# Long-convolution cross mixer with skip term and routed plus shared experts

A Trainium2 kernel in raw Bass, and a series of changes to it. Each change is traced through the code, then its result is given.

The kernel loops over four groups of channels: the Pool engine forms outer products, the tensor engine applies Toeplitz filters as matmuls, and the vector engine finishes the mix, normalises it and routes each token to experts. Each fp32 operand of the convolution, gate and expert matmuls is split into an fp16 high part, written by the scalar engine, and an fp16 low part, written by the vector engine, and each such product sums three partial products. A shared expert fills GATE and UP, is gated through `silu` and `hm`, and gives the base rows that the sync queue stores to `out`. Afterwards 39 tiles of 128 routed tokens are gathered from `xf_dram`, run through their expert and accumulated into `out` by indirect DMA, with four `ids` slots and two buffers each for `xg` and `yg`. Every engine runs its own instruction stream, and counting semaphores order the buffers between them.

## The inputs

The reference program's inputs, by name, type and shape:

~~~text
x: float32 [8, 256, 512]
fside_S2_0: float32 [256]
ctx_2048: float32 [8, 256, 512]
L0_xattn_k: float32 [32, 512]
L0_ffn_gate_w: float32 [8, 512]
L0_ffn_shared_wg: float32 [704, 512]
L0_ffn_shared_wu: float32 [704, 512]
L0_ffn_shared_wd: float32 [512, 704]
L0_ffn_exp_wg: float32 [8, 352, 512]
L0_ffn_exp_wu: float32 [8, 352, 512]
L0_ffn_exp_wd: float32 [8, 512, 352]
~~~

## The kernel

This version passes the check below. Parts that the changes do not touch are left out, as marked.

~~~python
from contextlib import ExitStack
import concourse.bass as bass
from concourse import mybir
ALU = mybir.AluOpType
ACT = mybir.ActivationFunctionType
AX_X = mybir.AxisListType.X
F32 = mybir.dt.float32
F16 = mybir.dt.float16
I32 = mybir.dt.int32
U32 = mybir.dt.uint32
P = 128
B, S, L = 8, 256, 512
NH = 8
H = S // NH
LB = L // P
HG = 8
G = H // HG
RG = HG * NH
TG = B * RG
Q = TG // P
T = B * S
COLS = B * NH * NH
E = 8
FF = 352
FK = -(-FF // P)
SFF = 704
SM = -(-SFF // P)
SFP = SM * P
SH_GU = LB * 2 * SFP
SH_W = SH_GU + SM * L
SH_PIECE = 1024
SH_PIECES = SH_W // SH_PIECE
EX_W = 2 * LB * FF + FK * L
EX_PARTS = 4
EX_PIECE = EX_W // EX_PARTS
TILES = 2 * T // P + E - 1
TROWS = E * T + E * P
RING = 4
EPS = 1e-5
ROUTE_SCALE = 2.5
WS = 256.0
SLOTS = -(-TILES // RING) * RING
CONST_W = 4 * P + 20 + SLOTS + Q
KREV = L + P
def xattn_moe(nc, x, ctx_in, skip, krev, gate_w, shared_w, expert_w, consts, table0, zeros, out):
# ... lines 46 to 49 left out
    xf_dram = nc.dram_tensor("normed_tokens", [T + P, L], F32).ap()
    xf_rows = xf_dram[0:T, :].rearrange("(b g r) l -> g b r l", b=B, g=G)
    table = nc.dram_tensor("pair_table", [TROWS, 2], I32).ap()
    with ExitStack() as stack:
        def sb(name, shape, dt):
            return stack.enter_context(nc.sbuf_tensor(name, shape, dt))
        def sem(name):
            return stack.enter_context(nc.semaphore(name))
        ps = stack.enter_context(nc.psum_tensor("banks", [P, 8, 512], F32))
        arena = sb("arena", [P, E * EX_W], F32)
        place = [0]
        def carve(words):
            place[0] += words
            return arena[:, place[0] - words:place[0]]
# ... lines 64 to 89 left out
        skipped = hm
        hTh = sb("hTh", [P, SM, TG], F16)
        hTl = sb("hTl", [P, SM, TG], F16)
        stage = [sb(f"stage{i}", [P, EX_PIECE], F32) for i in range(2)]
        con = sb("con", [P, CONST_W], F32)
        ident, block8, before, ones = (con[:, i * P:(i + 1) * P] for i in range(4))
        iota8 = con[:, 4 * P:4 * P + 8]
        minus_half = con[:, 4 * P + 8:4 * P + 12]
        first_row = con[:, 4 * P + 12:4 * P + 20]
        tile_no = con[0:1, 4 * P + 20:4 * P + 20 + SLOTS]
        row_base = con[:, 4 * P + 20 + SLOTS:CONST_W]
# ... lines 101 to 122 left out
        wtop = sb("wtop", [P, Q, 2], F32)
        next_row = sb("next_row", [P, E], F32)
        n_i = sb("n_i", [1, E], I32)
        n_f = sb("n_f", [1, E], F32)
# ... lines 127 to 132 left out
        tile_w = sb("tile_w", [1, SLOTS], I32)
        ids = [sb(f"ids{i}", [P, 2], I32) for i in range(RING)]
        xg = [mixT[:, i * L:(i + 1) * L] for i in range(2)]
        yg = [mixT[:, (2 + i) * L:(3 + i) * L] for i in range(2)]
# ... lines 137 to 144 left out
        init_done = sem("init_done")
        base_stored = sem("base_stored")
        xf_stored = sem("xf_stored")
        pairs_stored = sem("pairs_stored")
        ids_in = [sem(f"ids_in{i}") for i in range(RING)]
        gathered = [sem(f"gathered{i}") for i in range(2)]
        added = sem("added")
        kv_ready = sem("kv_ready")
        kvh_ready = sem("kvh_ready")
# ... lines 154 to 167 left out
        xf_ready = sem("xf_ready")
        xfT_ready = sem("xfT_ready")
        xfh_ready = sem("xfh_ready")
        xfl_ready = sem("xfl_ready")
        logit_ready = sem("logit_ready")
        score_ready = sem("score_ready")
        picked_ready = sem("picked_ready")
        rank_ready = sem("rank_ready")
        rank_used = sem("rank_used")
        pair_ready = sem("pair_ready")
        gu_ready = sem("gu_ready")
        silu_ready = sem("silu_ready")
        hm_done = sem("hm_done")
        hh_ready = sem("hh_ready")
        hl_ready = sem("hl_ready")
        down_ready = sem("down_ready")
        base_ready = sem("base_ready")
        piece_h = sem("piece_h")
        piece_l = sem("piece_l")
        gate_split_h = sem("gate_split_h")
        gate_split_l = sem("gate_split_l")
        tiles_ready = sem("tiles_ready")
        dve_step = sem("dve_step")
        pool_passed = sem("pool_passed")
        r_gu = sem("r_gu")
        r_silu = sem("r_silu")
        r_hm = sem("r_hm")
        r_xT = sem("r_xT")
        r_xh = sem("r_xh")
        r_xl = sem("r_xl")
        r_hT = sem("r_hT")
        r_hh = sem("r_hh")
        r_hl = sem("r_hl")
        r_down = sem("r_down")
        r_y = sem("r_y")
        bank = [ps[:, i, :] for i in range(8)]
        GATE, UP = bank[4], bank[5]
        def turns_of(name, g):
            if name == "prep":
                for q in range(Q):
                    yield tokT_done, 2 * (Q * g + q) + 1
                    yield tokT_done, 2 * (Q * g + q) + 2
                    yield skip_done, Q * g + q + 1
            elif name == "out":
                for q in range(Q):
                    yield x1_done, Q * g + q + 1
            elif name == "xf":
# ... lines 215 to 226 left out
        def turn_bank(name, g, k):
            n = sum(len(list(turns_of(*w))) for w in turn_order[:turn_order.index((name, g))])
            return bank[6 + (n + k) % 2]
        def backwards(v):
            return bass.AP(v.tensor, v.offset + L - 1, [v.ap[0], [-1, L]])
        def heads(v):
            return v.rearrange("p (a r) -> p a r", r=RG)
        block = stack.enter_context(nc.Block())
        @block.sync
        def _(sp):
            def load_filter(s, par):
                sp.dma_start(filt_raw[par], filters[bass.ds(s, 1), :, :].rearrange("o p l -> (o p) l")
                             ).then_inc(filt_in[par], 16)
            def next_filter(s, par):
                sp.wait_ge(kvl_ready, s - 1)
                load_filter(s, par)
            def load_tokens(g):
                for b2 in range(2):
                    rows = slice(b2 * RG, (b2 + 1) * RG)
                    sp.dma_start(ctx_tok[rows, :, :], ctx_rows[g].rearrange("(q t) r l -> t r q l", t=2)[b2]
                                 ).then_inc(tok_in[g], 16)
                    sp.dma_start(x_tok[g % 3][rows, :, :], x_rows[g].rearrange("(q t) r l -> t r q l", t=2)[b2]
                                 ).then_inc(tok_in[g], 16)
            def store(dst, src, done):
                for b2 in range(2):
                    sp.dma_start(dst.rearrange("(q t) r l -> t r q l", t=2)[b2],
                                 src[b2 * RG:(b2 + 1) * RG, :, :]).then_inc(done, 16)
            def load_shared(i, par):
                sp.dma_start(stage[par][:, 0:SH_PIECE], shared_w[:, bass.ds(i * SH_PIECE, SH_PIECE)]
                             ).then_inc(stage_in[par], 16)
            def next_shared(i, par):
                sp.wait_ge(piece_l, i - 1)
                load_shared(i, par)
            def load_expert(e):
                for c in range(EX_PARTS):
                    par = (SH_PIECES + c) % 2
                    sp.wait_ge(piece_l, SH_PIECES - 1 + e * EX_PARTS + c)
                    sp.dma_start(stage[par][:], expert_w[bass.ds(e, 1), :, c * EX_PIECE:(c + 1) * EX_PIECE]
                                 .rearrange("e p n -> (e p) n")).then_inc(stage_in[par], 16)
# ... lines 266 to 276 left out
            for g in range(G):
                s0 = g * HG
                if g < G - 1:
                    sp.wait_ge(skip_done, Q * (g + 1))
                    if g >= 2:
                        sp.wait_ge(base_stored, 32 * (g - 1))
                    load_tokens(g + 1)
                next_filter(s0 + 2, 0)
                if g == 0:
                    next_shared(2, 0)
                else:
                    sp.wait_ge(xf_ready, Q * g)
                    store(xf_rows[g - 1], normed, xf_stored)
                pairs = 3 if g < G - 1 else 2
                with sp.Fori(0, pairs) as j:
                    for u in range(2):
                        next_filter(s0 + 3 + 2 * j + u, (1 + u) % 2)
# ... lines 294 to 296 left out
                if g > 0:
                    sp.wait_ge(base_ready, Q * g)
                    store(out_rows[g - 1], x_tok[(g - 1) % 3], base_stored)
            sp.wait_ge(xf_ready, Q * G)
            store(xf_rows[G - 1], normed, xf_stored)
            with sp.Fori(0, E - 1) as e:
                load_expert(e)
            sp.wait_ge(base_ready, Q * G)
            store(out_rows[G - 1], x_tok[(G - 1) % 3], base_stored)
            load_expert(E - 1)
            def load_ids(t, slot):
                r = sp.value_load(tile_row[0:1, bass.ds(t, 1)], min_val=0, max_val=TROWS - P)
                sp.dma_start(ids[slot][:], table[bass.ds(r, P), :]).then_inc(ids_in[slot], 16)
            sp.wait_ge(tiles_ready, 1)
            sp.wait_ge(pairs_stored, 16 * G * Q * 2)
            for t in range(RING):
                load_ids(t, t)
            with sp.Fori(0, TILES // RING - 1) as j:
                for u in range(RING):
                    sp.wait_ge(added, 16 * (j * RING + u + 1))
                    load_ids(RING + j * RING + u, u)
            for t in range(TILES // RING * RING, TILES):
                sp.wait_ge(added, 16 * (t - RING + 1))
                load_ids(t, t % RING)
            sp.wait_ge(base_stored, 32 * G)
            sp.wait_ge(xf_stored, 32 * G)
            sp.wait_ge(init_done, 48)
            sp.wait_ge(added, 16 * TILES)
        @block.gpsimd
        def _(pool):
            def outer(s, h, g, par):
                v = heads(vT[g % 2])[:, :, bass.ds(h * NH, NH)]
                c = heads(cT[g % 2])[:, :, bass.ds(h * NH, NH)]
                shape = [P, LB * B, NH, NH]
                nc.gpsimd.tensor_tensor(kv[par].rearrange("p (a i j) -> p a i j", i=NH, j=NH),
                                        v[:, :, :, None].to_broadcast(shape), c[:, :, None, :].to_broadcast(shape),
                                        ALU.mult).then_inc(kv_ready, 1)
            def inverse_root(n):
                pool.wait_ge(var_ready, n + 1)
                nc.gpsimd.tensor_tensor(rstd[:], var_eps[:], minus_half, ALU.pow).then_inc(rstd_ready, 1)
            def store_pairs(g):
                pool.wait_ge(pair_ready, g + 1)
                for q in range(Q):
                    for k in range(2):
                        nc.gpsimd.indirect_dma_start(
                            out=table, out_offset=bass.IndirectOffsetOnAxis(ap=row[:, q, k:k + 1], axis=0),
                            in_=pair[:, q, k, :], in_offset=None).then_inc(pairs_stored, 16)
            pool.wait_ge(const_in, 48)
            inverse_root(0)
            pool.wait_ge(tokT_done, 2 * Q)
            outer(0, 0, 0, 0)
            pool.wait_ge(init_done, 48)
            for g in range(G):
                s0 = g * HG
                if g == 0:
                    outer(s0 + 1, 1, g, 1)
                else:
                    pool.wait_ge(kvl_ready, s0)
                    outer(s0 + 1, 1, g, 1)
                if g < G - 1:
                    inverse_root(2 * g + 1)
                with pool.Fori(0, 3) as j:
                    for u in range(2):
                        pool.wait_ge(kvl_ready, s0 + 2 * j + u + 1)
                        outer(s0 + 2 + 2 * j + u, 2 + 2 * j + u, g, u)
                if g < G - 1:
                    pool.wait_ge(tokT_done, 2 * Q * (g + 2))
                    pool.wait_ge(kvl_ready, s0 + HG - 1)
                    outer(s0 + HG, 0, g + 1, 0)
                inverse_root(2 * g + 2 if g < G - 1 else 2 * G - 1)
                if g > 0:
                    store_pairs(g - 1)
            store_pairs(G - 1)
            def gather(slot, par, n):
                pool.wait_ge(ids_in[slot], 16 * n)
                pool.sem_inc(pool_passed, 1)
                pool.wait_ge(xf_stored, 32 * G)
                nc.gpsimd.indirect_dma_start(
                    out=xg[par], out_offset=None, in_=xf_dram,
                    in_offset=bass.IndirectOffsetOnAxis(ap=ids[slot][:, 0:1], axis=0)).then_inc(gathered[par], 16)
            def add_tile(t, slot, par):
                pool.wait_ge(r_y, t + 1)
                if not isinstance(t, int) or t > 0:
                    pool.wait_ge(added, 16 * t)
                pool.sem_inc(pool_passed, 1)
                pool.wait_ge(base_stored, 32 * G)
                nc.gpsimd.indirect_dma_start(
                    out=out, out_offset=bass.IndirectOffsetOnAxis(ap=ids[slot][:, 0:1], axis=0),
                    in_=yg[par], in_offset=None, compute_op=ALU.add).then_inc(added, 16)
            pool.wait_ge(outT_ready, Q * G)
            gather(0, 0, 1)
            gather(1, 1, 1)
            pool.wait_ge(r_xT, 1)
            gather(2, 0, 1)
            add_tile(0, 0, 0)
            with pool.Fori(0, (TILES - 3) // RING) as j:
                for u in range(1, RING + 1):
                    pool.wait_ge(r_xT, RING * j + u + 1)
                    gather((u + 2) % RING, u % 2, j + 1 + (u + 2) // RING)
                    add_tile(RING * j + u, u % RING, u % 2)
            for t in range(TILES - 2, TILES):
                add_tile(t, t % RING, t % 2)
        @block.tensor
        def _(pe):
            turn = [0]
            def take():
                k = turn[0]
                turn[0] += 1
                if k >= 2:
                    pe.wait_ge(*turn_read[k - 2])
                return bank[6 + k % 2]
            def split_products(dst, w, x, n):
                for k in range(n):
                    (wh, wl), (xh, xl) = w(k), x(k)
                    nc.tensor.matmul(dst, wh, xh, start=(k == 0), stop=False)
                    nc.tensor.matmul(dst, wh, xl, start=False, stop=False)
                    last = nc.tensor.matmul(dst, wl, xh, start=False, stop=(k == n - 1))
                return last
            def convolve(s, par, first=False):
                pe.wait_ge(kvl_ready, s + 1)
                for n in range(LB):
                    if not first:
                        pe.wait_ge(prod_done, LB * s - LB + 1 + n)
                    last = split_products(
                        bank[n],
                        lambda m: (fh[par][:, (n - m) * P:(n - m + 1) * P], fl[par][:, (n - m) * P:(n - m + 1) * P]),
                        lambda m: (kvh[par][:, m * COLS:(m + 1) * COLS], kvl[par][:, m * COLS:(m + 1) * COLS]), n + 1)
                    last.then_inc(conv_ready, 1)
            def transpose_tile(dst, src, done):
                for lb in range(LB):
                    last = nc.tensor.transpose(dst[:, lb * P:(lb + 1) * P], src(lb), ident)
                last.then_inc(done, 1)
            def prepare(g, q):
                if q == 0:
                    pe.wait_ge(tok_in[g], 64)
                transpose_tile(take(), lambda lb: ctx_tok[:, q, lb * P:(lb + 1) * P], tokT_ready)
                t = take()
                pe.wait_ge(v_ready, Q * g + q + 1)
                transpose_tile(t, lambda lb: normed[:, q, lb * P:(lb + 1) * P], tokT_ready)
                t = take()
                pe.wait_ge(skip_ready, Q * g + q + 1)
                nc.tensor.matmul(t, block8, skipped[:], start=True, stop=True).then_inc(skipsum_ready, 1)
            def mix_out(g):
                pe.wait_ge(mix_done, HG * (g + 1))
                for q in range(Q):
                    transpose_tile(take(), lambda lb: mixT[:, lb * TG + q * P:lb * TG + (q + 1) * P], outT_ready)
            def normed_out(g):
                for q in range(Q):
                    t = take()
                    pe.wait_ge(xf_ready, Q * g + q + 1)
                    transpose_tile(t, lambda lb: normed[:, q, lb * P:(lb + 1) * P], xfT_ready)
                t = take()
                pe.wait_ge(xfl_ready, Q * (g + 1))
                pe.wait_ge(gate_split_l, 1)
                for q in range(Q):
                    last = split_products(
                        t[:, q * E:(q + 1) * E],
                        lambda lb: (xfh[:, lb, q * P:(q + 1) * P], xfl[:, lb, q * P:(q + 1) * P]),
                        lambda lb: (gate_h[:, lb * E:(lb + 1) * E], gate_l[:, lb * E:(lb + 1) * E]), LB)
                last.then_inc(logit_ready, 1)
            def ranks(g):
                t = take()
                pe.wait_ge(picked_ready, g + 1)
                for q in range(Q + 1):
                    for k in range(q):
                        last = nc.tensor.matmul(t[:, q * E:(q + 1) * E], ones, picked[:, k, :],
                                                start=(k == 0), stop=(k == Q - 1))
                    if q < Q:
                        nc.tensor.matmul(t[:, q * E:(q + 1) * E], before, picked[:, q, :], start=(q == 0), stop=True)
                last.then_inc(rank_ready, 1)
            def gate_up(g, m):
                pe.wait_ge(hm_done, SM * g + m + 1)
                if g > 0:
                    pe.wait_ge(base_ready, Q * g)
                for half, dst in ((0, GATE), (1, UP)):
                    last = split_products(
                        dst,
                        lambda lb: (gu_h[:, bass.ds((2 * lb + half) * SFP + m * P, P)],
                                    gu_l[:, bass.ds((2 * lb + half) * SFP + m * P, P)]),
                        lambda lb: (xfh[:, lb, :], xfl[:, lb, :]), LB)
                last.then_inc(gu_ready, 1)
            def down(g, q):
                if q == 0:
                    pe.wait_ge(hl_ready, SM * (g + 1))
                if q >= 2:
                    pe.wait_ge(base_ready, Q * g + q - 1)
                last = split_products(
                    bank[4 + q % 2],
                    lambda k: (hTh[:, k, q * P:(q + 1) * P], hTl[:, k, q * P:(q + 1) * P]),
                    lambda k: (d_h[:, k * L:(k + 1) * L], d_l[:, k * L:(k + 1) * L]), SM)
                last.then_inc(down_ready, 1)
            pe.wait_ge(const_in, 48)
            for q in range(Q):
                prepare(0, q)
            for g in range(G):
# ... lines 492 to 495 left out
                if g > 0:
                    normed_out(g - 1)
                with pe.Fori(0, 3) as j:
                    for u in range(2):
                        convolve(s0 + 1 + 2 * j + u, (1 + u) % 2)
# ... lines 501 to 511 left out
            normed_out(G - 1)
            with pe.Fori(0, early_experts) as m:
                gate_up(G - 1, m)
            for m in range(early_experts, SM):
                gate_up(G - 1, m)
            ranks(G - 1)
            for q in range(Q):
                down(G - 1, q)
            def tile_in(t, par, n):
                pe.wait_ge(gathered[par], n)
                transpose_tile(bank[2], lambda lb: xg[par][:, lb * P:(lb + 1) * P], r_xT)
            def tile_gate_up(t, par, w):
                pe.wait_ge(r_xl, t + 1)
                for half in range(2):
                    last = split_products(
                        bank[half][:, 0:FF],
                        lambda lb: (xgh[par][:, lb * P:(lb + 1) * P], xgl[par][:, lb * P:(lb + 1) * P]),
                        lambda lb: (experts[:, bass.ds(w + (half * LB + lb) * FF, FF)],
                                    experts[:, bass.ds(w + EX_W + (half * LB + lb) * FF, FF)]), LB)
                last.then_inc(r_gu, 1)
            def tile_hidden(t):
                pe.wait_ge(r_hm, t + 1)
                for k in range(FK):
                    c = min(k * P, FF - P)
                    last = nc.tensor.transpose(bank[3][:, k * P:(k + 1) * P], hm[:, c:c + P], ident)
                last.then_inc(r_hT, 1)
            def tile_down(t, w):
                pe.wait_ge(r_hl, t + 1)
                if not isinstance(t, int) or t > 0:
                    pe.wait_ge(r_y, t)
                last = split_products(
                    bank[4],
                    lambda k: (hgh[:, k * P:(k + 1) * P], hgl[:, k * P:(k + 1) * P]),
                    lambda k: (experts[:, bass.ds(w + 2 * LB * FF + k * L, L)],
                               experts[:, bass.ds(w + EX_W + 2 * LB * FF + k * L, L)]), FK)
                last.then_inc(r_down, 1)
            def weights_of(t):
                return pe.value_load(tile_w[0:1, bass.ds(t, 1)], min_val=0, max_val=(E - 1) * 2 * EX_W)
            pe.wait_ge(tiles_ready, 1)
            pe.wait_ge(piece_l, SH_PIECES + E * EX_PARTS)
            pe.wait_ge(base_ready, Q * G)
            pe.wait_ge(prod_done, LB * H)
            tile_in(0, 0, 16)
            tile_gate_up(0, 0, weights_of(0))
            tile_in(1, 1, 16)
            tile_hidden(0)
            for t in range(1, RING + 1):
                tile_gate_up(t, t % 2, weights_of(t))
                tile_in(t + 1, (t + 1) % 2, 16 * ((t + 1) // 2 + 1))
                tile_down(t - 1, weights_of(t - 1))
                tile_hidden(t)
            with pe.Fori(1, (TILES - 3) // RING) as j:
                for u in range(1, RING + 1):
                    t = RING * j + u
                    tile_gate_up(t, u % 2, weights_of(t))
                    tile_in(t + 1, (u + 1) % 2, 32 * j + 16 * ((u + 1) // 2 + 1))
                    tile_down(t - 1, weights_of(t - 1))
                    tile_hidden(t)
            for t in range(TILES - 2, TILES):
                tile_gate_up(t, t % 2, weights_of(t))
                if t + 1 < TILES:
                    tile_in(t + 1, (t + 1) % 2, 16 * ((t + 1) // 2 + 1))
                tile_down(t - 1, weights_of(t - 1))
                tile_hidden(t)
            tile_down(TILES - 1, weights_of(TILES - 1))
        @block.scalar
        def _(act):
            def high_parts(s, par, n, reuse=True):
                act.wait_ge(filt_in[par], 16 * n)
                if reuse:
                    act.wait_ge(conv_ready, LB * s - LB)
                nc.scalar.activation(fh[par], backwards(filt_raw[par]), ACT.Copy, scale=WS)
                act.wait_ge(kv_ready, s + 1)
                nc.scalar.activation(kvh[par], kv[par], ACT.Copy).then_inc(kvh_ready, 1)
            def turned(g):
                if g >= 2:
                    act.wait_ge(mix_done, HG * (g - 1))
                for q in range(Q):
                    for k, dst in enumerate((cT[g % 2], vT[g % 2])):
                        act.wait_ge(tokT_ready, 2 * (Q * g + q) + k + 1)
                        nc.scalar.copy(dst.rearrange("p (a t) -> p a t", a=LB)[:, :, q * P:(q + 1) * P],
                                       turn_bank("prep", g, 3 * q + k).rearrange("p (a t) -> p a t", a=LB)
                                       ).then_inc(tokT_done, 1)
            def normed_high(g):
                if g > 0:
                    act.wait_ge(gu_ready, SM * g)
                for q in range(Q):
                    act.wait_ge(xfT_ready, Q * g + q + 1)
                    nc.scalar.copy(xfh[:, :, q * P:(q + 1) * P],
                                   turn_bank("xf", g, q).rearrange("p (a t) -> p a t", a=LB)).then_inc(xfh_ready, 1)
                act.wait_ge(logit_ready, g + 1)
                nc.scalar.activation(score[:], turn_bank("xf", g, Q)[:, 0:Q * E].rearrange("p (q e) -> p q e", e=E),
                                     ACT.Sigmoid, scale=1 / WS).then_inc(score_ready, 1)
            def gated(g, m):
                act.wait_ge(gu_ready, SM * g + m + 1)
                nc.scalar.activation(silu[:], GATE, ACT.Silu, scale=1 / WS).then_inc(silu_ready, 1)
                act.wait_ge(hm_done, SM * g + m + 2)
                if g > 0:
                    act.wait_ge(down_ready, Q * g)
                nc.scalar.copy(hTh[:, bass.ds(m, 1), :].rearrange("p o t -> p (o t)"), hm[:]).then_inc(hh_ready, 1)
            def piece(dst, par, n, width):
                act.wait_ge(stage_in[par], 16 * n)
                nc.scalar.activation(dst, stage[par][:, 0:width], ACT.Copy, scale=WS).then_inc(piece_h, 1)
            def expert(e):
                for c in range(EX_PARTS):
                    i = SH_PIECES + c
                    piece(experts[:, bass.ds(e * (2 * EX_W) + c * EX_PIECE, EX_PIECE)], i % 2,
                          i // 2 + 1 + e * (EX_PARTS // 2), EX_PIECE)
            act.wait_ge(const_in, 48)
            nc.scalar.activation(gate_h[:], gate_raw[:], ACT.Copy, scale=WS).then_inc(gate_split_h, 1)
            turned(0)
            high_parts(0, 0, 1, reuse=False)
            for g in range(G):
                s0 = g * HG
                high_parts(s0 + 1, 1, s0 // 2 + 1, reuse=(g > 0))
                if g == 0:
                    for i in range(3):
                        piece(d_h[:, i * SH_PIECE:(i + 1) * SH_PIECE], i % 2, i // 2 + 1, SH_PIECE)
                else:
                    normed_high(g - 1)
                with act.Fori(0, 3) as j:
                    for u in range(2):
                        high_parts(s0 + 2 + 2 * j + u, u, s0 // 2 + 2 + j)
# ... lines 635 to 641 left out
            normed_high(G - 1)
            act.wait_ge(mix_done, H)
            with act.Fori(0, early_experts) as m:
                gated(G - 1, m)
                expert(m)
            for m in range(early_experts, SM):
                gated(G - 1, m)
            act.wait_ge(base_stored, 32 * (G - 1))
            for e in range(early_experts, E):
                if e == E - 1:
                    act.wait_ge(down_ready, Q * G)
                expert(e)
            def tile_high(t, par):
                act.wait_ge(r_xT, t + 1)
                nc.scalar.copy(xgh[par], bank[2]).then_inc(r_xh, 1)
            def tile_silu(t):
                act.wait_ge(r_gu, t + 1)
                nc.scalar.activation(silu[:, 0:FF], bank[0][:, 0:FF], ACT.Silu, scale=1 / WS).then_inc(r_silu, 1)
            def tile_out(t, slot, par):
                act.wait_ge(r_down, t + 1)
                if not isinstance(t, int) or t >= 2:
                    act.wait_ge(added, 16 * (t - 1))
                nc.scalar.activation(yg[par], bank[4], ACT.Copy, scale=ids[slot][:, 1:2].bitcast(F32)
                                     ).then_inc(r_y, 1)
            def tile_hidden_high(t):
                act.wait_ge(r_hT, t + 1)
                nc.scalar.copy(hgh, bank[3][:, 0:FK * P]).then_inc(r_hh, 1)
            tile_high(0, 0)
            tile_silu(0)
            tile_high(1, 1)
            tile_hidden_high(0)
            for t in range(1, RING + 1):
                tile_silu(t)
                tile_high(t + 1, (t + 1) % 2)
                tile_out(t - 1, (t - 1) % RING, (t - 1) % 2)
                tile_hidden_high(t)
            with act.Fori(1, (TILES - 3) // RING) as j:
                for u in range(1, RING + 1):
                    t = RING * j + u
                    tile_silu(t)
                    tile_high(t + 1, (u + 1) % 2)
                    tile_out(t - 1, (u - 1) % RING, (u - 1) % 2)
                    tile_hidden_high(t)
            for t in range(TILES - 2, TILES):
                tile_silu(t)
                if t + 1 < TILES:
                    tile_high(t + 1, (t + 1) % 2)
                tile_out(t - 1, (t - 1) % RING, (t - 1) % 2)
                tile_hidden_high(t)
            tile_out(TILES - 1, (TILES - 1) % RING, (TILES - 1) % 2)
        @block.vector
        def _(dve):
            steps = [0]
            def link(*ins):
                for i in ins:
                    i.then_inc(dve_step, 1)
                    steps[0] += 1
                dve.wait_ge(dve_step, steps[0])
            def low_parts(s, par):
                dve.wait_ge(kvh_ready, s + 1)
                nc.vector.scalar_tensor_tensor(out=fl[par], in0=backwards(filt_raw[par]), scalar=WS, in1=fh[par],
                                               op0=ALU.mult, op1=ALU.subtract)
                nc.vector.tensor_tensor(kvl[par], kv[par], kvh[par], ALU.subtract).then_inc(kvl_ready, 1)
            def finish(s, h, g):
                if not isinstance(s, int) or s > 0:
                    dve.wait_ge(mix_done, s)
                for n in range(LB):
# ... lines 709 to 718 left out
            def moments(src, n):
                link(*[nc.vector.bn_stats(stats[:, q, :], src[:, q, :]) for q in range(Q)])
                link(*[nc.vector.bn_aggr(meanvar[:, q, :], stats[:, q, :]) for q in range(Q)])
                nc.vector.tensor_scalar(var_eps[:], meanvar[:, :, 1], EPS, None, ALU.add).then_inc(var_ready, 1)
                dve.wait_ge(rstd_ready, n + 1)
            def normalise(src, done):
                for q in range(Q):
                    nc.vector.tensor_scalar(normed[:, q, :], src[:, q, :], meanvar[:, q, 0:1], rstd[:, q:q + 1],
                                            ALU.subtract, ALU.mult).then_inc(done, 1)
            def values(g):
                dve.wait_ge(tok_in[g], 64)
                if g >= 2:
                    dve.wait_ge(xf_stored, 32 * (g - 1))
                moments(x_tok[g % 3], 0 if g == 0 else 2 * g - 1)
                if g >= 2:
                    dve.wait_ge(xfT_ready, Q * (g - 1))
                normalise(x_tok[g % 3], v_ready)
            def skip_product(g, q):
                if q > 0:
                    dve.wait_ge(skipsum_ready, Q * g + q)
                dve.wait_ge(v_ready, Q * g + q + 1)
                nc.vector.scalar_tensor_tensor(out=skipped[:], in0=ctx_tok[:, q, :], scalar=skip_col[:, g:g + 1],
                                               in1=normed[:, q, :], op0=ALU.mult, op1=ALU.mult).then_inc(skip_ready, 1)
            def skip_term(g, q):
                dve.wait_ge(skipsum_ready, Q * g + q + 1)
                if q + 1 < Q:
                    skip_product(g, q + 1)
                c, r = ctx_tok[:, q, :], x_tok[g % 3][:, q, :]
                dve.wait_ge(tokT_done, 2 * (Q * g + q) + 1)
                t = nc.vector.tensor_tensor(c, turn_bank("prep", g, 3 * q + 2), c, ALU.mult)
                link(t)
                nc.vector.tensor_tensor(r, r, c, ALU.add).then_inc(skip_done, 1)
            def normed_low(g):
                for q in range(Q):
                    dve.wait_ge(xfh_ready, Q * g + q + 1)
                    c = slice(q * P, (q + 1) * P)
                    nc.vector.tensor_tensor(xfl[:, :, c], turn_bank("xf", g, q).rearrange("p (a t) -> p a t", a=LB),
                                            xfh[:, :, c], ALU.subtract).then_inc(xfl_ready, 1)
# ... lines 757 to 769 left out
            def pairs(g):
# ... lines 771 to 774 left out
                link(nc.vector.tensor_tensor(rank[:], t[:, 0:Q * E].rearrange("p (q e) -> p q e", e=E),
                                             next_row[:, None, :].to_broadcast([P, Q, E]), ALU.add))
                nc.vector.tensor_tensor(next_row[:], next_row[:], t[:, Q * E:(Q + 1) * E], ALU.add
                                        ).then_inc(rank_used, 1)
                for k in range(2):
# ... lines 780 to 791 left out
            def tile_table():
                dve.wait_ge(rank_used, G)
                link(nc.vector.tensor_tensor(n_f[:], next_row[0:1, :], first_row[0:1, :], ALU.subtract))
                link(nc.vector.tensor_scalar(n_i[:], n_f[:], float(P - 1), None, ALU.add))
                link(nc.vector.tensor_scalar(n_i[:], n_i[:], P.bit_length() - 1, None, ALU.arith_shift_right))
# ... lines 797 to 809 left out
            def gated(g, m):
                dve.wait_ge(silu_ready, SM * g + m + 1)
                nc.vector.scalar_tensor_tensor(out=hm[:], in0=UP, scalar=1 / WS, in1=silu[:], op0=ALU.mult,
                                               op1=ALU.mult).then_inc(hm_done, 1)
                dve.wait_ge(hh_ready, SM * g + m + 1)
                one = "p o t -> p (o t)"
                nc.vector.tensor_tensor(hTl[:, bass.ds(m, 1), :].rearrange(one), hm[:],
                                        hTh[:, bass.ds(m, 1), :].rearrange(one), ALU.subtract).then_inc(hl_ready, 1)
            def add_shared(g, q):
                dve.wait_ge(down_ready, Q * g + q + 1)
                r = x_tok[g % 3][:, q, :]
                nc.vector.scalar_tensor_tensor(out=r, in0=bank[4 + q % 2], scalar=1 / WS, in1=r, op0=ALU.mult,
                                               op1=ALU.add).then_inc(base_ready, 1)
            def mixed(g):
                for q in range(Q):
                    dve.wait_ge(outT_ready, Q * g + q + 1)
                    r = x_tok[g % 3][:, q, :]
                    nc.vector.scalar_tensor_tensor(out=r, in0=turn_bank("out", g, q), scalar=1 / WS, in1=r,
                                                   op0=ALU.mult, op1=ALU.add).then_inc(x1_done, 1)
                dve.wait_ge(x1_done, Q * (g + 1))
                moments(x_tok[g % 3], 2 * g + 2 if g < G - 1 else 2 * G - 1)
                normalise(x_tok[g % 3], xf_ready)
            def piece(dst, high, par, n, width):
                dve.wait_ge(piece_h, n + 1)
                nc.vector.scalar_tensor_tensor(out=dst, in0=stage[par][:, 0:width], scalar=WS, in1=high, op0=ALU.mult,
                                               op1=ALU.subtract).then_inc(piece_l, 1)
            def expert(e):
                for c in range(EX_PARTS):
                    at = e * (2 * EX_W) + c * EX_PIECE
                    piece(experts[:, bass.ds(at + EX_W, EX_PIECE)], experts[:, bass.ds(at, EX_PIECE)],
                          (SH_PIECES + c) % 2, SH_PIECES + e * EX_PARTS + c, EX_PIECE)
            dve.wait_ge(const_in, 48)
            nc.vector.tensor_copy(next_row[:], first_row).then_inc(hm_done, 1)
            values(0)
            dve.wait_ge(gate_split_h, 1)
            nc.vector.scalar_tensor_tensor(out=gate_l[:], in0=gate_raw[:], scalar=WS, in1=gate_h[:], op0=ALU.mult,
                                           op1=ALU.subtract).then_inc(gate_split_l, 1)
            skip_product(0, 0)
            for q in range(Q):
                skip_term(0, q)
            low_parts(0, 0)
            for g in range(G):
                s0 = g * HG
                low_parts(s0 + 1, 1)
                finish(s0, 0, g)
                if g == 0:
                    for i in range(3):
                        c = slice(i * SH_PIECE, (i + 1) * SH_PIECE)
                        piece(d_l[:, c], d_h[:, c], i % 2, i, SH_PIECE)
                else:
                    normed_low(g - 1)
                    pick(g - 1)
                if g < G - 1:
                    values(g + 1)
                with dve.Fori(0, 3) as j:
                    for u in range(2):
                        h = 1 + 2 * j + u
# ... lines 867 to 887 left out
            pick(G - 1)
            with dve.Fori(0, early_experts) as m:
                gated(G - 1, m)
                expert(m)
            for m in range(early_experts, SM):
                gated(G - 1, m)
            pairs(G - 1)
# ... lines 895 to 900 left out
            def tile_low(t, par):
                dve.wait_ge(r_xh, t + 1)
                nc.vector.tensor_tensor(xgl[par], bank[2], xgh[par], ALU.subtract).then_inc(r_xl, 1)
            def tile_gated(t):
                dve.wait_ge(r_silu, t + 1)
                nc.vector.scalar_tensor_tensor(out=hm[:, 0:FF], in0=bank[1][:, 0:FF], scalar=1 / WS,
                                               in1=silu[:, 0:FF], op0=ALU.mult, op1=ALU.mult).then_inc(r_hm, 1)
            def tile_hidden_low(t):
                dve.wait_ge(r_hh, t + 1)
                nc.vector.tensor_tensor(hgl, bank[3][:, 0:FK * P], hgh, ALU.subtract).then_inc(r_hl, 1)
# ... lines 911 to 913 left out
            tile_hidden_low(0)
            with dve.Fori(0, (TILES - 3) // 2) as j:
                for u in range(1, 3):
                    t = 2 * j + u
                    tile_gated(t)
                    tile_low(t + 1, (u + 1) % 2)
                    tile_hidden_low(t)
            for t in range(TILES - 2, TILES):
                tile_gated(t)
                if t + 1 < TILES:
                    tile_low(t + 1, (t + 1) % 2)
                tile_hidden_low(t)
def constants():
    import numpy as np
    con = np.zeros((P, CONST_W), np.float32)
    p = np.arange(P)
# ... lines 930 to 942 left out
def kernel(x, fside_S2_0, ctx_2048, L0_xattn_k, L0_ffn_gate_w, L0_ffn_shared_wg, L0_ffn_shared_wu, L0_ffn_shared_wd,
           L0_ffn_exp_wg, L0_ffn_exp_wu, L0_ffn_exp_wd):
    import numpy as np
    import concourse.bacc as bacc
    from concourse.bass_utils import run_bass_kernel_spmd
    def rows(w, n):
        w = w.reshape(*w.shape[:-2], n, P, w.shape[-1])
        w = np.moveaxis(w, -3, -2)
        return w.reshape(*w.shape[:-2], n * w.shape[-1])
    def padded(w, n):
        return np.concatenate([w, np.zeros((*w.shape[:-1], n - w.shape[-1]), w.dtype)], -1)
# ... lines 954 to 964 left out
    arrays = {
        "x": a["x"], "ctx": a["ctx"], "skip": np.tile(a["skip"].reshape(G, RG).T, (2, 1)),
        "krev": padded(a["k"][:, ::-1], KREV),
        "gate_w": rows(a["gate"].T, LB),
        "shared_w": np.concatenate([rows(sd, SM), rows(gu, LB)], -1),
        "expert_w": np.concatenate([rows(t(a["eg"]), LB), rows(t(a["eu"]), LB), rows(t(ed), FK)], -1),
        "consts": con, "table0": table, "zeros": zeros,
# ... lines 972 to 974 left out
    args = [nc.dram_tensor(k, v.shape, mybir.dt.from_np(v.dtype), kind="ExternalInput").ap() for k, v in arrays.items()]
    out = nc.dram_tensor("out", (T + P, L), F32, kind="ExternalOutput").ap()
# ... lines 977 to 980 left out
~~~

## The check

Each version is built for the chip and then run in the instruction-level simulator with its race detector on. The run must end, and the outputs must be finite and agree with the reference within bounds. A version can fail by a data race (a PSUM bank conflict among them), a semaphore race, a deadlock, NaN or inf, wrong values, a read of memory that it has not written, or a refusal by the build. The simulator fills memory that was never written with NaN and refuses most reads of bytes that still belong to an earlier tile.

## Change 1, to the kernel above

~~~diff
--- before.py
+++ after.py
@@ -386,15 +386,15 @@
             pool.wait_ge(outT_ready, Q * G)
             gather(0, 0, 1)
             gather(1, 1, 1)
-            pool.wait_ge(r_xT, 1)
-            gather(2, 0, 1)
-            add_tile(0, 0, 0)
-            with pool.Fori(0, (TILES - 3) // RING) as j:
-                for u in range(1, RING + 1):
+            with pool.Fori(0, TILES // RING) as j:
+                for u in range(RING):
                     pool.wait_ge(r_xT, RING * j + u + 1)
                     gather((u + 2) % RING, u % 2, j + 1 + (u + 2) // RING)
-                    add_tile(RING * j + u, u % RING, u % 2)
-            for t in range(TILES - 2, TILES):
+                    add_tile(RING * j + u, u, u % 2)
+            for t in range(TILES // RING * RING, TILES):
+                if t + 2 < TILES:
+                    pool.wait_ge(r_xT, t + 1)
+                    gather((t + 2) % RING, t % 2, (t + 2) // RING + 1)
                 add_tile(t, t % RING, t % 2)
         @block.tensor
         def _(pe):
~~~

The change folds the Pool queue's separate first tile into a Fori that starts at tile 0 and runs TILES // RING rounds, with a tail that gathers and adds the remaining tiles. Two things are to be checked: whether each gather's slot, par and ids_in count belong to tile t + 2, and whether loop and tail together gather and add each of the TILES tiles exactly once.

In the loop t = 4j + u with u = 0 to 3. The gather takes slot `(u + 2) % RING`, which is (t + 2) % 4, and par `u % 2`, which is (t + 2) % 2. Its count `j + 1 + (u + 2) // RING` equals (t + 2) // 4 + 1, the number of id loads that slot has had once tile t + 2's ids are in. The wait on `r_xT` for t + 1 means that tile t has been transposed out of `xg[par]` before the gather overwrites it. An `ids` slot is reloaded only after `added` covers the tile that used it, so slot, buffer and count all belong to tile t + 2.

TILES is 39, so the loop runs 9 rounds: it gathers tiles 2 to 37 and adds tiles 0 to 35. The tail takes t = 36, 37, 38. Only t = 36 has t + 2 < 39; it gathers tile 38 from slot 2 with count 10, and tiles 2, 6, ..., 38 are ten loads. With the two gathers in front that makes 39 gathers, and 36 + 3 = 39 adds. The wait on `added` at t = 0 asks for 0.

Verdict: it passes the check.

Result: the version passed the check.

## Change 2, on top of change 1

~~~diff
--- before.py
+++ after.py
@@ -376,8 +376,7 @@
                     in_offset=bass.IndirectOffsetOnAxis(ap=ids[slot][:, 0:1], axis=0)).then_inc(gathered[par], 16)
             def add_tile(t, slot, par):
                 pool.wait_ge(r_y, t + 1)
-                if not isinstance(t, int) or t > 0:
-                    pool.wait_ge(added, 16 * t)
+                pool.wait_ge(added, 16 * t)
                 pool.sem_inc(pool_passed, 1)
                 pool.wait_ge(base_stored, 32 * G)
                 nc.gpsimd.indirect_dma_start(
@@ -465,7 +464,7 @@
                         nc.tensor.matmul(t[:, q * E:(q + 1) * E], before, picked[:, q, :], start=(q == 0), stop=True)
                 last.then_inc(rank_ready, 1)
             def gate_up(g, m):
-                pe.wait_ge(hm_done, SM * g + m + 1)
+                pe.wait_ge(hm_done, SM * g + m)
                 if g > 0:
                     pe.wait_ge(base_ready, Q * g)
                 for half, dst in ((0, GATE), (1, UP)):
@@ -555,12 +554,7 @@
             tile_gate_up(0, 0, weights_of(0))
             tile_in(1, 1, 16)
             tile_hidden(0)
-            for t in range(1, RING + 1):
-                tile_gate_up(t, t % 2, weights_of(t))
-                tile_in(t + 1, (t + 1) % 2, 16 * ((t + 1) // 2 + 1))
-                tile_down(t - 1, weights_of(t - 1))
-                tile_hidden(t)
-            with pe.Fori(1, (TILES - 3) // RING) as j:
+            with pe.Fori(0, (TILES - 3) // RING) as j:
                 for u in range(1, RING + 1):
                     t = RING * j + u
                     tile_gate_up(t, u % 2, weights_of(t))
@@ -605,7 +599,7 @@
             def gated(g, m):
                 act.wait_ge(gu_ready, SM * g + m + 1)
                 nc.scalar.activation(silu[:], GATE, ACT.Silu, scale=1 / WS).then_inc(silu_ready, 1)
-                act.wait_ge(hm_done, SM * g + m + 2)
+                act.wait_ge(hm_done, SM * g + m + 1)
                 if g > 0:
                     act.wait_ge(down_ready, Q * g)
                 nc.scalar.copy(hTh[:, bass.ds(m, 1), :].rearrange("p o t -> p (o t)"), hm[:]).then_inc(hh_ready, 1)
@@ -670,7 +664,11 @@
             tile_silu(0)
             tile_high(1, 1)
             tile_hidden_high(0)
-            for t in range(1, RING + 1):
+            tile_silu(1)
+            tile_high(2, 0)
+            tile_out(0, 0, 0)
+            tile_hidden_high(1)
+            for t in range(2, 5):
                 tile_silu(t)
                 tile_high(t + 1, (t + 1) % 2)
                 tile_out(t - 1, (t - 1) % RING, (t - 1) % 2)
@@ -839,7 +837,7 @@
                     piece(experts[:, bass.ds(at + EX_W, EX_PIECE)], experts[:, bass.ds(at, EX_PIECE)],
                           (SH_PIECES + c) % 2, SH_PIECES + e * EX_PARTS + c, EX_PIECE)
             dve.wait_ge(const_in, 48)
-            nc.vector.tensor_copy(next_row[:], first_row).then_inc(hm_done, 1)
+            nc.vector.tensor_copy(next_row[:], first_row)
             values(0)
             dve.wait_ge(gate_split_h, 1)
             nc.vector.scalar_tensor_tensor(out=gate_l[:], in0=gate_raw[:], scalar=WS, in1=gate_h[:], op0=ALU.mult,
~~~

The change drops the hm_done increment on the next_row copy, lowers both hm_done waits by one, makes add_tile's added wait unconditional, and regroups the peeled tiles of the tensor and scalar queues. Two things are to be checked: whether the lowered hm_done waits still cover the accesses to GATE, UP and hm, and whether the next_row copy is complete before pairs reads it.

With the copy's increment gone, the vector `gated` raises `hm_done` once per product, so the count is 6g + m when all products before (g, m) are finished. `gate_up` waits for exactly that. The previous product's instruction reads UP and has itself waited for `silu_ready`, which the scalar engine raises after reading GATE, so both banks have been read. The scalar copy to `hTh` waits for 6g + m + 1, so `hm` holds product m. After writing `hm` the vector queue waits for `hh_ready` of 6g + m + 1, so product m + 1 cannot overwrite it early. The first `gate_up` waits for 0, so the chain starts.

`next_row` is written and read on the vector queue. All of `values(0)` stands between the copy and `pairs`, and in it `link` waits on the vector queue for `dve_step` increments of vector instructions issued after the copy, so the copy is complete too.

The scalar regrouping keeps tiles 1 to 4: one body for tile 1, then `range(2, 5)`. The tensor loop's 9 trips cover tiles 1 to 36 with the same thresholds. The `added` wait asks 0 at tile 0.

Verdict: it passes the check.

Result: the version passed the check.

## Change 3, on top of change 2

~~~diff
--- before.py
+++ after.py
@@ -188,7 +188,6 @@
         gate_split_l = sem("gate_split_l")
         tiles_ready = sem("tiles_ready")
         dve_step = sem("dve_step")
-        pool_passed = sem("pool_passed")
         r_gu = sem("r_gu")
         r_silu = sem("r_silu")
         r_hm = sem("r_hm")
@@ -369,22 +368,20 @@
             store_pairs(G - 1)
             def gather(slot, par, n):
                 pool.wait_ge(ids_in[slot], 16 * n)
-                pool.sem_inc(pool_passed, 1)
-                pool.wait_ge(xf_stored, 32 * G)
                 nc.gpsimd.indirect_dma_start(
                     out=xg[par], out_offset=None, in_=xf_dram,
                     in_offset=bass.IndirectOffsetOnAxis(ap=ids[slot][:, 0:1], axis=0)).then_inc(gathered[par], 16)
             def add_tile(t, slot, par):
                 pool.wait_ge(r_y, t + 1)
                 pool.wait_ge(added, 16 * t)
-                pool.sem_inc(pool_passed, 1)
-                pool.wait_ge(base_stored, 32 * G)
                 nc.gpsimd.indirect_dma_start(
                     out=out, out_offset=bass.IndirectOffsetOnAxis(ap=ids[slot][:, 0:1], axis=0),
                     in_=yg[par], in_offset=None, compute_op=ALU.add).then_inc(added, 16)
+            pool.wait_ge(xf_stored, 32 * G)
             pool.wait_ge(outT_ready, Q * G)
             gather(0, 0, 1)
             gather(1, 1, 1)
+            pool.wait_ge(base_stored, 32 * G)
             with pool.Fori(0, TILES // RING) as j:
                 for u in range(RING):
                     pool.wait_ge(r_xT, RING * j + u + 1)
~~~

The change deletes pool_passed and moves the xf_stored and base_stored waits out of gather and add_tile, to single waits before the first gather and before the Pool loop. Two things are to be checked: whether the single waits order every gather after the xf_dram stores and every accumulate after the base stores to out, and whether base_stored can reach 32 * G without anything queued behind its wait.

`pool.wait_ge(xf_stored, 32 * G)` stands on the Pool queue in front of `gather(0, 0, 1)` and asks for 128. `xf_stored` gets 2 DMAs of 16 for each of 4 groups, 128 in all, so the wait passes only with every `xf_rows` store landed. Each later gather on that queue stands behind this wait, so it is covered too. `base_stored` has the same total of 128, and its wait stands before the Pool loop. The loop and its tail hold every `add_tile`; the two earlier instructions are gathers, which read `xf_dram` and leave `out` alone. Every accumulate therefore follows the full count.

The sync queue issues its last `store(out_rows[G - 1], ...)` before any `load_ids`. `gather(0, 0, 1)` waits for `ids_in[0]`, so when Pool reaches the `base_stored` wait that store has already been issued. It needs `base_ready` of 16, which comes from the vector `add_shared` on the tensor `down`, work that precedes the routed tiles and uses none of the Pool instructions behind the wait. The printed code only increments `pool_passed` and never waits on it, so its removal holds nothing up.

Verdict: it passes the check.

Result: the version passed the check.

## Change 4, on top of change 2

~~~diff
--- before.py
+++ after.py
@@ -837,7 +837,7 @@
                     piece(experts[:, bass.ds(at + EX_W, EX_PIECE)], experts[:, bass.ds(at, EX_PIECE)],
                           (SH_PIECES + c) % 2, SH_PIECES + e * EX_PARTS + c, EX_PIECE)
             dve.wait_ge(const_in, 48)
-            nc.vector.tensor_copy(next_row[:], first_row)
+            nc.vector.tensor_copy(next_row[:], first_row).then_inc(hm_done, 1)
             values(0)
             dve.wait_ge(gate_split_h, 1)
             nc.vector.scalar_tensor_tensor(out=gate_l[:], in0=gate_raw[:], scalar=WS, in1=gate_h[:], op0=ALU.mult,
~~~

The change attaches an hm_done increment to the copy into next_row and leaves the hm_done waits in gate_up and the scalar gated as they are. Two things are to be checked: whether gate_up's wait still means that the previous product has finished reading UP, and whether the scalar gated's wait still means that hm holds product m when it is copied to hTh.

`hm_done` now becomes 1 at the copy into `next_row`, before any product exists, so after n products it reads n + 1. `gate_up(g, m)` waits for 6g + m, which is met after 6g + m - 1 products. `gate_up(0, 1)` may thus write GATE and UP while product 0 is still being read. That is a fault, but it needs a second product; `hm` goes wrong already at product 0.

The scalar `gated(0, 0)` raises `silu_ready` with its Silu and then waits for `hm_done` of 0 + 0 + 1 = 1. The copy has already supplied that 1, so the wait passes at once and the scalar copy reads `hm` into `hTh`. The vector `gated(0, 0)` waits for `silu_ready` of 1 and then writes `hm`. The Silu stands before the scalar copy, so its increment says nothing about that copy having finished, and the vector wait on `hh_ready` comes only after the write. The read and the write of `hm` are unordered both ways, and `hTh` can take the bytes that `skipped`, the same buffer, left there.

Verdict: it fails with a data race.

Result: the version failed with a data race.

~~~text
RaceCondition: Single-core race (core 0)
WRITE(hm) without proper synchronization with prior op READ(hm) which is Activation instruction #55, but this WRITE is only synchronized with Activation instructions through #54.
Prior Instruction I-5104 : ACT TensorCopy out=[dt.float16@hTh_set:R[Activation_tmp_5109][[3072, 128], [1, 512]]] in=[dt.float32@hm_set:[[512, 128], [1, 512]]]  update:S[hh_ready]++1
[cut]
~~~

## Change 5, on top of change 2

~~~diff
--- before.py
+++ after.py
@@ -599,7 +599,7 @@
             def gated(g, m):
                 act.wait_ge(gu_ready, SM * g + m + 1)
                 nc.scalar.activation(silu[:], GATE, ACT.Silu, scale=1 / WS).then_inc(silu_ready, 1)
-                act.wait_ge(hm_done, SM * g + m + 1)
+                act.wait_ge(hm_done, SM * g + m + 2)
                 if g > 0:
                     act.wait_ge(down_ready, Q * g)
                 nc.scalar.copy(hTh[:, bass.ds(m, 1), :].rearrange("p o t -> p (o t)"), hm[:]).then_inc(hh_ready, 1)
~~~

The change raises the hm_done threshold in the scalar gated from SM * g + m + 1 to SM * g + m + 2 and leaves the increments as they are. Two things are to be checked: whether hm_done can reach that threshold without the hh_ready increment that follows the wait, and whether hm still holds product m when it is copied to hTh.

In the version it starts from, `hm_done` is raised by the vector `gated`, once per product, and the copy into `next_row` adds nothing. At the first product the scalar `gated(0, 0)` runs its Silu and then waits for 0 + 0 + 2 = 2. The Silu lets the vector `gated(0, 0)` write `hm`, which brings the count to 1.

The vector queue then stops at `dve.wait_ge(hh_ready, SM * g + m + 1)`, which asks for 1. The instruction that raises `hh_ready` is the scalar copy into `hTh`, and it stands behind the wait for 2. The second increment of `hm_done` belongs to the vector `gated(0, 1)`, which stands behind the `hh_ready` wait on its own queue and also needs a second Silu, behind the same scalar wait. So `hm_done` stays at 1, `hh_ready` stays at 0, and each engine waits for the other.

For the second place, the threshold of 6g + m + 2 names the product after m, which would have replaced product m in the single `hm` buffer. The copy is never issued, so no stale `hm` is read; the two engines stand still.

Verdict: it deadlocks.

Result: the version deadlocked.

~~~text
DeadlockException: Deadlock detected!
simulate(): machine quiescent with 5 timeline(s) still parked — deadlock:
  Core 0: DVE waits for ACT, ACT waits for DVE.
  The program has branches, so an instruction said to be still to come may never run.
  Core 0: DVE is stuck at I-7490 (FusedRegOps, just before kernel.py:814): hh_ready (Sem149) is 0 and must be >= 1. ACT I-5106 (TensorCopy, kernel.py:605) would add 1, but comes 1 instruction after I-7444, where ACT is stuck; 7 more instructions would add to it.
  Core 0: ACT is stuck at I-7444 (FusedRegOps, just before kernel.py:605): hm_done (Sem148) is 1 and must be >= 2. DVE I-6036 (TensorScalarPtr, kernel.py:810) adds 1 on each pass of its loop, and DVE is stuck in that loop at I-7490; 7 more instructions would add to it.
[cut]
~~~
